# Single-head attention block with layer norms and a router-scaled feed-forward layer

A Trainium2 kernel in raw Bass for eight cores, and a series of changes to it. Each change is traced through the code, then its result is given.

Each core computes 2048 query rows against 4096 keys. It first forms the products `am` and `bm` of the projection weights, normalises `x` into `xn`, and keeps a transposed copy in `xnT`. Code for 16 query tiles, partly a loop and partly unrolled, then computes scores in four chunks with a chunk-wise softmax, the context, the output projection and two layer norms. Four groups of 512 rows follow through `ffn1`, `router`, `ffn2` and `finish_y`. SBUF buffers share bytes by fixed offsets (`R1`, `R2`, `T1`, `T2`, `AM`, `BM`, `ST`). `Queues` puts each instruction on one engine's list, and every order between engines is a semaphore count passed in `after`, where `None` entries are dropped.

## The inputs

The reference program's inputs, by name, type and shape, before any split over the cores:

~~~text
L0_attn_x: float32 [4, 4096, 1024]
L0_attn_W_qkv: float32 [3072, 1024]
L0_attn_W_out: float32 [1024, 1024]
L0_ffn_router_w: float32 [1024, 8]
L0_ffn_w1: float32 [1024, 4096]
L0_ffn_b1: float32 [4096]
L0_ffn_w2: float32 [4096, 1024]
L0_ffn_b2: float32 [1024]
~~~

## The kernel

This version passes the check below.

~~~python
import numpy as np
import ml_dtypes
import concourse.bass as bass
import concourse.mybir as mybir
from concourse.bass_utils import run_bass_kernel_spmd
F32 = mybir.dt.float32
BF16 = mybir.dt.bfloat16
AF = mybir.ActivationFunctionType
ALU = mybir.AluOpType
AX = mybir.AxisListType.X
H = 1024
HC = 8
TQ = 2048
NQT = 16
NQG = 4
TKV = 4096
NKT = 32
FF = 4096
NFC = 32
NTP = 16
ENGINES = ("sync", "gpsimd", "vector", "scalar", "tensor")
SEM_OF = {"vector": "vS", "scalar": "sS", "tensor": "tS", "gpsimd": "gS"}
RING = {"sync": ("ySy", 16), "gpsimd": ("yGp", 24)}
SEM_NAMES = (["vS", "sS", "tS", "gS"]
             + [f"ySy{i}" for i in range(16)]
             + [f"yGp{i}" for i in range(24)])
class Queues:
    def __init__(self):
        self.items = {e: [] for e in ENGINES}
        self.count = {n: 0 for n in SEM_NAMES}
        self.issued = {"sync": 0, "gpsimd": 0}
    def put(self, eng, fn, after=(), sig=True):
        name = SEM_OF[eng] if sig else None
        if sig:
            self.count[name] += 1
        self.items[eng].append((tuple(t for t in after if t), fn, name, 1))
        return (name, self.count[name]) if sig else None
    def dma(self, eng, fn, after=()):
        base, size = RING[eng]
        k = self.issued[eng]
        self.issued[eng] += 1
        name = f"{base}{k % size}"
        turn = [(name, self.count[name])] if self.count[name] else []
        self.count[name] += 16
        self.items[eng].append((tuple(t for t in after if t) + tuple(turn),
                                fn, name, 16))
        return (name, self.count[name])
    def now(self, eng):
        n = SEM_OF[eng]
        return (n, self.count[n]) if self.count[n] else None
    def emit(self, block, sems):
        for eng in ENGINES:
            def body(e, items=self.items[eng]):
                seen = {}
                for after, fn, name, inc in items:
                    for s, v in after:
                        if v > seen.get(s, 0):
                            e.wait_ge(sems[s], v)
                            seen[s] = v
                    ins = fn(e)
                    if name is not None:
                        ins.then_inc(sems[name], inc)
            getattr(block, eng)(body)
def build_program():
    nc = bass.Bass("TRN2", target_bir_lowering=False)
    def dram(name, shape, dt, kind="ExternalInput"):
        return nc.dram_tensor(name, shape, dt, kind=kind).ap()
    xo = dram("xo", [TQ, H], F32)
    xr = dram("xr", [TQ, H], F32)
    wq = dram("wq", [H, H], F32)
    wk = dram("wk", [H, H], F32)
    wv = dram("wv", [H, H], F32)
    wo = dram("wo", [H, H], F32)
    w1 = dram("w1", [H, FF], F32)
    w2 = dram("w2", [FF, H], F32)
    b1r = dram("b1r", [128, 32], F32)
    b2t = dram("b2t", [128, H], F32)
    rwr = dram("rwr", [128, 64], F32)
    idb = dram("idb", [128, 128], BF16)
    y = dram("y", [TQ, H], F32, "ExternalOutput")
    qs = dram("qs", [NQT, 128, H], BF16, "Internal")
    x2s = dram("x2s", [NQT, 128, H], F32, "Internal")
    xns = dram("xns", [TQ, H], BF16, "Internal")
    Q = Queues()
    V = lambda fn, after=(), sig=True: Q.put("vector", fn, after, sig)
    A = lambda fn, after=(), sig=True: Q.put("scalar", fn, after, sig)
    G = lambda fn, after=(), sig=True: Q.put("gpsimd", fn, after, sig)
    DS = lambda o, i, after=(): Q.dma(
        "sync", lambda e, o=o, i=i: e.dma_start(o, i), after)
    DG = lambda o, i, after=(): Q.dma(
        "gpsimd", lambda e, o=o, i=i: e.dma_start(o, i), after)
    DT = lambda o, i, after=(): Q.dma(
        "sync", lambda e, o=o, i=i: e.dma_start_transpose(o, i), after)
    def MM(o, l, m, first, last, after=(), sig=False):
        return Q.put("tensor", lambda e, o=o, l=l, m=m, f=first, s=last:
                     e.matmul(o, l, m, start=f, stop=s), after, sig)
    def TP(o, i, after=(), sig=False):
        return Q.put("tensor", lambda e, o=o, i=i:
                     e.transpose(o, i, ident[:, :]), after, sig)
    KB = 1024
    arena = nc.alloc_sbuf_tensor("arena", [128, 212800], mybir.dt.uint8)
    base = nc.sbuf_base - 212800
    def at(name, cols, dt, off):
        return nc.alloc_sbuf_tensor_at(name, [128, cols], dt,
                                       offset=base + off)
    R1, R2 = 0, 64 * KB
    T1, T2, AM, BM = 128 * KB, 144 * KB, 160 * KB, 176 * KB
    ST, QT, SM = 192 * KB, 200 * KB, 204 * KB
    xnT = at("xnT", HC * TKV, BF16, R1)
    w1b = at("w1b", HC * FF, BF16, R1)
    xn = at("xn", NKT * H, BF16, R2)
    w2b = at("w2b", NFC * H, BF16, R2)
    wqb = at("wqb", HC * H, BF16, T1)
    wkb = at("wkb", HC * H, BF16, T2)
    wvb = at("wvb", HC * H, BF16, T1)
    wob = at("wob", HC * H, BF16, T2)
    am = at("am", HC * H, BF16, AM)
    bm = at("bm", HC * H, BF16, AM)
    qst = [at(f"qst{n}", 4 * H, BF16, o)
           for n, o in enumerate((ST, BM, BM + 8 * KB))]
    pb = [at(f"pb{p}", TKV, BF16, T1 + p * 8 * KB) for p in range(2)]
    pT = [at(f"pT{p}", NKT * 128, BF16, T2 + p * 8 * KB) for p in range(2)]
    xf = [at(f"xf{p}", H, F32, BM + p * 4 * KB) for p in range(3)]
    xnb = [at(f"xnb{p}", H, BF16, BM + 12 * KB + p * 2 * KB) for p in range(2)]
    ub = [at(f"ub{p}", H, BF16, ST + p * 2 * KB) for p in range(2)]
    uT = [at(f"uT{p}", H, BF16, ST + 4 * KB + p * 2 * KB) for p in range(2)]
    qt = [at(f"qt{p}", H, BF16, QT + p * 2 * KB) for p in range(2)]
    x2T = [at(f"x2T{p}", HC * 512, BF16, T1 + p * 8 * KB) for p in range(2)]
    h1 = [at("h1a", 16 * 512, BF16, T2), at("h1b", 16 * 512, BF16, AM)]
    x2r = [at(f"x2r{p}", H, F32, BM + p * 4 * KB) for p in range(2)]
    yt = [at(f"yt{p}", H, F32, BM + 8 * KB + p * 4 * KB) for p in range(2)]
    b2b = at("b2b", H, F32, ST)
    small = [SM]
    def sm(name, cols, dt=F32):
        t = at(name, cols, dt, small[0])
        small[0] += (cols * (4 if dt is F32 else 2) + 31) // 32 * 32
        assert small[0] <= 212800
        return t
    ident = sm("ident", 128, BF16)
    eps = sm("eps", 1)
    mhalf = sm("mhalf", 1)
    b1f = sm("b1f", 32)
    rwb = sm("rwb", 64, BF16)
    st = sm("st", 4 * 12)
    mva = sm("mva", 2 * NKT)
    rsa = sm("rsa", NKT)
    nma = sm("nma", NKT)
    nmx = sm("nmx", 8)
    lsm = sm("lsm", 8)
    esm = sm("esm", 8)
    cfs = sm("cfs", 8)
    lws = sm("lws", 8)
    nmi = sm("nmi", 2)
    lsu = sm("lsu", 2)
    lin = sm("lin", 2)
    st1 = sm("st1", 2 * 12)
    st2 = sm("st2", 2 * 12)
    mv1 = sm("mv1", 2 * 2)
    mv2 = sm("mv2", 2 * 2)
    rs1 = sm("rs1", 2)
    rs2 = sm("rs2", 2)
    nm1 = sm("nm1", 2)
    nm2 = sm("nm2", 2)
    rl = sm("rl", 32)
    rmx = sm("rmx", 4)
    rex = sm("rex", 32)
    rsu = sm("rsu", 4)
    rt8 = sm("rt8", 32)
    rw4 = sm("rw4", 8)
    sc = sm("sc", 2 * 4)
    s2 = sm("s2", 2 * 4)
    ve = sm("ve", 2)
    sr = sm("sr", 2)
    pAll = nc.alloc_psum_tensor("pAll", [128, 4096], F32)
    bank = [pAll[:, b * 512:(b + 1) * 512] for b in range(8)]
    pair = [pAll[:, b * 1024:(b + 1) * 1024] for b in range(4)]
    tbank = [pAll[:, b * 512:(b + 1) * 512].bitcast(BF16) for b in range(8)]
    t_eps = V(lambda e: e.memset(eps[:, :], 1e-5))
    t_mh = V(lambda e: e.memset(mhalf[:, :], -0.5))
    t_tab = A(lambda e: e.activation(rex[:, 0:1], eps[:, 0:1], AF.Ln),
              [t_eps])
    t_q, t_k, t_x = [], [[], []], []
    def fetch_x(t, after=()):
        src = xo if t < NQT else xr
        row = (t % NQT) * 128
        t_x.append(DG(xn[:, t * H:(t + 1) * H], src[row:row + 128, :], after))
    t_id = DS(ident[:, :], idb[:, :])
    t_b1 = DS(b1f[:, :], b1r[:, :])
    def fetch_k(c, half):
        row = slice(c * 128, (c + 1) * 128)
        k = slice(half * 512, (half + 1) * 512)
        t_k[half].append(DG(wkb[:, c * H + half * 512:c * H + half * 512 + 512],
                            wk[row, k]))
    for c in range(HC):
        t_q.append(DG(wqb[:, c * H:(c + 1) * H],
                      wq[c * 128:(c + 1) * 128, :]))
        fetch_k(c, c // 4)
        if c == 3:
            for n in range(4):
                fetch_k(n, 1)
    for c in range(4, HC):
        if c == 7:
            fetch_x(1)
        fetch_k(c, 0)
        if c == 4:
            fetch_x(0)
    for t in range(2, NQT):
        fetch_x(t)
    t_xT = [None] * NKT
    def keys(t):
        return xnT[:, t * H:(t + 1) * H].rearrange("p (c k) -> p c k", c=HC)
    def keys4(t, c, n=4):
        return xnT[:, t * H:(t + n) * H].rearrange(
            "p (t c k) -> p c t k", t=n, c=HC)[:, c]
    t_ln = [None] * NKT
    t_rs = {}
    units = [[t] for t in range(12)] + [[t, t + 1] for t in range(12, NKT, 2)]
    def columns(u, buf):
        t = units[u]
        return buf[:, t[0]:t[-1] + 1]
    def moments(u):
        t = units[u]
        return mva[:, 2 * t[0]:2 * t[-1] + 2].rearrange("p (t k) -> p t k",
                                                        k=2)
    def stats_x(u):
        agg = []
        for t in units[u]:
            s = (t % 4) * 12
            xt = xn[:, t * H:(t + 1) * H]
            a = V(lambda e, s=s, xt=xt: e.bn_stats(st[:, s:s + 6],
                                                   xt[:, 0:512]), [t_x[t]])
            b = V(lambda e, s=s, xt=xt: e.bn_stats(st[:, s + 6:s + 12],
                                                   xt[:, 512:1024]))
            agg.append(V(lambda e, s=s, t=t: e.bn_aggr(
                mva[:, 2 * t:2 * t + 2], st[:, s:s + 12]), [a, b]))
        mv, r = moments(u), columns(u, rsa)
        a = A(lambda e: e.activation(r, mv[:, :, 1], AF.Ln, bias=eps[:, 0:1]),
              agg + [t_eps])
        t_rs[u] = A(lambda e: e.activation(r, r, AF.Exp, scale=-0.5), [a])
    def apply_x(u):
        mv, r, m = moments(u), columns(u, rsa), columns(u, nma)
        a = V(lambda e: e.scalar_tensor_tensor(m, mv[:, :, 0], -1.0, r,
                                               ALU.mult, ALU.mult), [t_rs[u]])
        for t in units[u]:
            xt = xn[:, t * H:(t + 1) * H]
            t_ln[t] = V(lambda e, xt=xt, t=t: e.tensor_scalar(
                xt, xt, rsa[:, t:t + 1], nma[:, t:t + 1], ALU.mult, ALU.add),
                [a])
            if t >= NTP:
                t_xT[t] = DT(keys(t), xt, [t_ln[t]])
    units_done = [0]
    applied = [0]
    def norm_apply():
        if applied[0] < units_done[0]:
            apply_x(applied[0])
            applied[0] += 1
    def norm_next():
        u = units_done[0]
        stats_x(u)
        if applied[0] < u:
            norm_apply()
        units_done[0] += 1
    free = {}
    def transpose_x(t):
        b = 6 + t % 2
        for j in range(HC):
            tok = TP(tbank[b][:, j * 128:(j + 1) * 128],
                     xn[:, t * H + j * 128:t * H + (j + 1) * 128],
                     [t_ln[t], t_id, free[b]] if j == 0 else (), j == HC - 1)
        dst = keys(t)
        src = tbank[b].rearrange("p (c t) -> p c t", c=HC)
        t_xT[t] = free[b] = A(lambda e: e.copy(dst, src), [tok])
    t_am = [[None] * HC, [None] * HC]
    part = [at(f"part{i}", 512, F32, R2 + 32 * KB + i * 2 * KB)
            for i in range(HC)]
    rest = [at(f"rest{i}", 512, F32, R2 + 48 * KB + i * 2 * KB)
            for i in range(4)]
    t_part = [None] * HC
    def am_step(i, half, c, b, first, last, aft):
        return MM(bank[b], wqb[:, c * H + i * 128:c * H + (i + 1) * 128],
                  wkb[:, c * H + half * 512:c * H + (half + 1) * 512],
                  first, last, aft, last)
    def scaled(eng, o, b, tok):
        if eng == "act":
            return A(lambda e: e.mul(o, bank[b], 0.03125), [tok])
        return V(lambda e: e.tensor_scalar(o, bank[b], 0.03125, None,
                                           ALU.mult), [tok])
    def am_cols(i, half):
        return am[:, i * H + half * 512:i * H + (half + 1) * 512]
    for c in range(4):
        for i in range(HC):
            tok = am_step(i, 0, c, i, c == 0, c == 3,
                          [t_q[c], t_k[0][c]] if i == 0 else ())
            if c == 3:
                t_part[i] = free[i] = scaled("dve" if i % 2 else "act",
                                             part[i][:, :], i, tok)
    for rows in (range(4), range(4, HC)):
        for c in range(4):
            for i in rows:
                aft = [t_k[1][c]] if i == 0 else []
                if c == 0:
                    aft.append(free[i])
                am_step(i, 1, c, i, c == 0, False, aft)
    for c in range(4, HC):
        for i in range(HC):
            tok = am_step(i, 1, c, i, False, c == HC - 1,
                          [t_q[c], t_k[1][c]] if i == 0 else ())
            if c == HC - 1:
                t_am[1][i] = free[i] = scaled("dve" if i % 2 else "act",
                                              am_cols(i, 1), i, tok)
    norm_next()
    last_bank = (0, 1, 2, 3, 4, 5, 7, 6)
    t_last = [None] * HC
    def last_step(i, c):
        aft = [t_k[0][c]] if i == 0 else []
        if c == 4:
            aft.append(free[last_bank[i]])
        t_last[i] = am_step(i, 0, c, last_bank[i], c == 4, c == HC - 1, aft)
    def last_out(i):
        b, o, p = last_bank[i], am_cols(i, 0), part[i][:, :]
        if i % 2 == 0:
            t_am[0][i] = free[b] = V(lambda e: e.scalar_tensor_tensor(
                o, bank[b], 0.03125, p, ALU.mult, ALU.add),
                [t_last[i], t_part[i]])
        else:
            r = rest[i // 2][:, :]
            free[b] = scaled("act", r, b, t_last[i])
            t_am[0][i] = G(lambda e: e.tensor_tensor(o, r, p, ALU.add),
                           [free[b], t_part[i]])
    for c in range(4, 7):
        for i in range(7):
            last_step(i, c)
    norm_apply()
    transpose_x(0)
    norm_next()
    for i in range(7):
        last_step(i, 7)
        if i == 0:
            last_out(0)
            norm_apply()
    for c in range(4, HC):
        last_step(7, c)
    t_amm = t_last[7]
    for i in (1, 6, 3, 2, 5, 4, 7):
        last_out(i)
    t_v, t_o = [], []
    for c in range(0, HC, 2):
        t_v.append(DG(
            wvb[:, c * H:(c + 2) * H].rearrange("p (c o) -> p c o", c=2),
            wv[c * 128:(c + 2) * 128, :].rearrange("(c p) o -> p c o", p=128),
            [t_amm]))
        t_o.append(DG(
            wob[:, c * H:(c + 2) * H].rearrange("p (c o) -> p c o", c=2),
            wo[c * 128:(c + 2) * 128, :].rearrange("(c p) o -> p c o", p=128),
            [t_amm]))
    for t in range(NQT, NKT):
        fetch_x(t, t_am[0] if t == NQT else ())
    t_rw = DG(rwb[:, :], rwr[:, :])
    t_qt, t_s = {}, {}
    def load_q(i):
        t_qt[i] = DS(qt[i % 2][:, :], qs[i],
                     [t_qs[i], t_s.get((i - 2, 3))])
    t_qs = [None] * NQT
    rot = [0]
    def next_free():
        b = rot[0] % 6
        rot[0] += 1
        return b
    def q_part(g, j, b, t0, n):
        for i in range(HC):
            aft = []
            if i == 0:
                aft = t_xT[4 * g + t0:4 * g + t0 + n]
                if t0 == 0:
                    aft.append(free[b])
            if g == 0 and t0 == 0 and j % 4 == 0:
                aft.append(t_am[j // 4][i])
            tok = MM(bank[b][:, t0 * 128:(t0 + n) * 128],
                     am[:, i * H + j * 128:i * H + (j + 1) * 128],
                     keys4(4 * g + t0, i, n),
                     i == 0, i == HC - 1, aft, i == HC - 1)
        return tok
    def q_out(g, j, b, tok, toks):
        o = qst[g % 3][:, :].rearrange("p (k j t) -> p k j t", k=4,
                                       j=HC)[:, :, j]
        s = bank[b].rearrange("p (k t) -> p k t", k=4)
        war = t_qs[4 * (g - 3)] if g >= 3 else None
        free[b] = A(lambda e: e.copy(o, s), [tok, war])
        toks.append(free[b])
    t_qo = []
    def store_q(g):
        d = DS(qs[4 * g:4 * g + 4].rearrange("k p f -> p k f"),
               qst[g % 3][:, :].rearrange("p (k f) -> p k f", k=4), t_qo[g])
        for k in range(4):
            t_qs[4 * g + k] = d
    t_bm = []
    def form_b(n):
        hc, half = n // 2, n % 2
        b = next_free()
        for c in range(HC):
            aft = [free[b]] if c == 0 else []
            if n == 0:
                aft += [t_v[c // 2], t_o[c // 2]]
            tok = MM(bank[b], wvb[:, c * H + hc * 128:c * H + (hc + 1) * 128],
                     wob[:, c * H + half * 512:c * H + (half + 1) * 512],
                     c == 0, c == HC - 1, aft, c == HC - 1)
        o = bm[:, hc * H + half * 512:hc * H + (half + 1) * 512]
        free[b] = A(lambda e: e.copy(o, bank[b]), [tok])
        t_bm.append(free[b])
    norm_at = {1: (0, 2, 5, 7), 3: (6,)}
    for g in range(NQG):
        toks = []
        if g == 0:
            first = [(4, 0), (5, 1), (6, 3), (7, 2), (0, 4), (1, 5)]
            for j, b in first[:2]:
                q_part(0, j, b, 0, 1)
            transpose_x(1)
            for j, b in first[2:4]:
                q_part(0, j, b, 0, 1)
            norm_next()
            norm_next()
            norm_apply()
            for j, b in first[:4]:
                q_part(0, j, b, 1, 1)
            q_part(0, 0, 4, 0, 2)
            transpose_x(2)
            q_part(0, 1, 5, 0, 2)
            transpose_x(3)
            norm_next()
            for j, b in first:
                q_part(0, j, b, 2, 1)
            norm_next()
            done = []
            for n, (j, b) in enumerate(first):
                done.append((j, b, q_part(0, j, b, 3, 1)))
                if n == 1:
                    q_out(0, *done[0], toks)
                    q_out(0, *done[1], toks)
                    norm_next()
                    transpose_x(4)
            norm_next()
            transpose_x(5)
            for d in done[2:4]:
                q_out(0, *d, toks)
            done.append((2, 0, q_part(0, 2, 0, 0, 4)))
            transpose_x(6)
            norm_next()
            q_part(0, 3, 1, 0, 2)
            transpose_x(7)
            done.append((3, 1, q_part(0, 3, 1, 2, 2)))
            for d in done[4:]:
                q_out(0, *d, toks)
            norm_next()
            rot[0] = 2
        if g == 2:
            norm_apply()
        for j in range(HC if g else 0):
            if j in norm_at.get(g, ()):
                norm_next()
            b = next_free()
            q_out(g, j, b, q_part(g, j, b, 0, 4), toks)
            if g < 3 and j in (0, 2, 4, 6):
                transpose_x(4 * (g + 1) + j // 2)
        t_qo.append(toks)
        if g == 0:
            store_q(0)
        if g == 1:
            load_q(0)
            load_q(1)
    rot[0] = 2
    for n in range(16):
        if n in (1, 3, 6, 8, 11, 13, 15):
            norm_next()
        form_b(n)
    norm_apply()
    t_bmm = Q.now("tensor")
    for g in (3, 1, 2):
        store_q(g)
    t_xf = {}
    t_exp, t_cf, t_resc, t_pT = {}, {}, {}, {}
    t_rows = []
    t_ctx, t_ub, t_uT, t_out = {}, {}, {}, {}
    t_x2, t_x2s, t_xnb, t_xns = {}, {}, {}, {}
    t_rstd = {}
    pair_free = {p: [free[2 * p], free[2 * p + 1]] for p in range(4)}
    out_free = []
    def load_x(i):
        t_xf[i] = DG(xf[i % 3][:, :], xo[i * 128:(i + 1) * 128, :],
                     [t_x2s.get(i - 3), t_xnb.get(i - 3), t_qs[4], t_qs[8]])
    def scores(i, c, pr=None):
        p = i % 2
        wide = i == NQT - 1 and c == 2
        if pr is None:
            pr = 3 if wide else c % 2
        aft = [t_qt[i]] + (out_free if wide else pair_free[pr])
        if i == 0:
            aft = aft + t_xT[8 * c:8 * c + 8]
        for j in range(HC):
            for hf in range(2):
                k = c * 1024 + hf * 512
                tok = MM(bank[2 * pr + hf], qt[p][:, j * 128:(j + 1) * 128],
                         keys4(k // 128, j),
                         j == 0, j == HC - 1,
                         aft if j == 0 and hf == 0 else (),
                         j == HC - 1 and hf == 1)
        t_s[(i, c)] = tok
        n = nmx[:, p * 4 + c:p * 4 + c + 1]
        mx = V(lambda e: e.tensor_reduce(n, pair[pr], AX, ALU.max,
                                         negate=True),
               [tok, t_cf.get(i - 2)])
        o = pb[p][:, c * 1024:(c + 1) * 1024]
        l = lsm[:, p * 4 + c:p * 4 + c + 1]
        t_exp[(i, c)] = A(
            lambda e: e.activation(o, pair[pr], AF.Exp, bias=n, accum_out=l),
            [mx, t_bmm, t_cf.get(i - 2), t_pT.get(i - 2)])
        pair_free[pr] = [t_exp[(i, c)]]
        if wide:
            out_free[:] = [t_exp[(i, c)]]
    def softmax_tail(i):
        p = i % 2
        sl = slice(p * 4, p * 4 + 4)
        nm_, l_, e_, c_, w_ = (x[:, sl] for x in (nmx, lsm, esm, cfs, lws))
        mi, su, li = (x[:, p:p + 1] for x in (nmi, lsu, lin))
        a = V(lambda e: e.tensor_reduce(mi, nm_, AX, ALU.min),
              [t_exp[(i, 3)]])
        a = A(lambda e: e.activation(e_, nm_, AF.Exp, bias=mi, scale=-1.0),
              [a])
        a = V(lambda e: e.tensor_tensor(w_, e_, l_, ALU.mult), [a])
        a = V(lambda e: e.reduce_sum(su, w_, axis=AX), [a])
        a = V(lambda e: e.reciprocal(li, su), [a])
        t_cf[i] = V(lambda e: e.tensor_scalar(c_, e_, li, None, ALU.mult),
                    [a])
    def rescale(i):
        p = i % 2
        t_resc[i] = []
        for c in range(4):
            o = pb[p][:, c * 1024:(c + 1) * 1024]
            t_resc[i].append(V(lambda e, o=o, c=c: e.tensor_scalar(
                o, o, cfs[:, p * 4 + c:p * 4 + c + 1], None, ALU.mult),
                [t_cf[i]]))
    def transpose_p(i):
        p = i % 2
        t_pT[i] = DT(pT[p][:, :].rearrange("p (b q) -> p b q", q=128),
                     pb[p][:, :], t_resc[i] + [t_ctx.get(i - 2), t_bmm])
    def context(i):
        p = i % 2
        for kb in range(NKT):
            for hf in range(2):
                aft = []
                if hf == 0 and kb == 0:
                    aft = [t_pT[i], t_ub.get(i - 1)]
                    if i == 0:
                        aft += pair_free[2]
                tok = MM(bank[4 + hf], pT[p][:, kb * 128:(kb + 1) * 128],
                         xn[:, kb * H + hf * 512:kb * H + (hf + 1) * 512],
                         kb == 0, kb == NKT - 1, aft,
                         hf == 1 and (kb == NKT - 1 or
                                      i == NQT - 1 and kb % 4 == 3))
                if i == NQT - 1 and hf == 1 and kb % 4 == 3:
                    t_rows.append(tok)
        t_ctx[i] = tok
    def copy_u(i):
        o = ub[i % 2][:, :]
        t_ub[i] = A(lambda e: e.copy(o, pair[2]),
                    [t_ctx[i], t_uT.get(i - 2), t_qs[NQT - 1]])
    def transpose_u(i):
        p = i % 2
        t_uT[i] = DT(uT[p][:, :].rearrange("p (b q) -> p b q", q=128),
                     ub[p][:, :], [t_ub[i], t_out.get(i - 2)])
    def out_proj(i):
        p = i % 2
        for j in range(HC):
            for hf in range(2):
                aft = []
                if j == 0 and hf == 0:
                    aft = [t_uT[i]] + out_free
                    if i == 0:
                        aft += t_bm
                tok = MM(bank[6 + hf], uT[p][:, j * 128:(j + 1) * 128],
                         bm[:, j * H + hf * 512:j * H + (hf + 1) * 512],
                         j == 0, j == HC - 1, aft, j == HC - 1 and hf == 1)
        t_out[i] = tok
    def rstd_gp(i, mv, r, after):
        p = i % 2
        a = V(lambda e: e.tensor_scalar(ve[:, p:p + 1],
                                        mv[:, 2 * p + 1:2 * p + 2], 1e-5,
                                        None, ALU.add), after)
        return G(lambda e: e.tensor_tensor(r, ve[:, p:p + 1], mhalf[:, :],
                                           ALU.pow), [a, t_mh])
    def norm_small(i, src, stt, mv, rs, nm, after):
        p = i % 2
        s = p * 12
        a = V(lambda e: e.bn_stats(stt[:, s:s + 6], src[:, 0:512]), after)
        b = V(lambda e: e.bn_stats(stt[:, s + 6:s + 12], src[:, 512:1024]))
        a = V(lambda e: e.bn_aggr(mv[:, 2 * p:2 * p + 2], stt[:, s:s + 12]),
              [a, b])
        r = rs[:, p:p + 1]
        if i >= NQT - 3:
            a = rstd_gp(i, mv, r, [a])
        else:
            a = A(lambda e: e.activation(r, mv[:, 2 * p + 1:2 * p + 2], AF.Ln,
                                         bias=eps[:, 0:1]), [a])
            a = A(lambda e: e.activation(r, r, AF.Exp, scale=-0.5), [a])
        return V(lambda e: e.scalar_tensor_tensor(
            nm[:, p:p + 1], mv[:, 2 * p:2 * p + 1], -1.0, r,
            ALU.mult, ALU.mult), [a])
    def finish_a(i):
        p = i % 2
        x = xf[i % 3][:, :]
        a = norm_small(i, pair[3], st1, mv1, rs1, nm1, [t_out[i]])
        if i >= NQT - 3:
            a = V(lambda e: e.tensor_scalar(x, x, nm1[:, p:p + 1], None,
                                            ALU.add), [a, t_xf[i]])
        else:
            a = A(lambda e: e.activation(x, x, AF.Identity,
                                         bias=nm1[:, p:p + 1]),
                  [a, t_xf[i]])
        t_x2[i] = V(lambda e: e.scalar_tensor_tensor(
            x, pair[3], rs1[:, p:p + 1], x, ALU.mult, ALU.add), [a])
        out_free[:] = [t_x2[i]]
        t_x2s[i] = DG(x2s[i], x, [t_x2[i]])
    def finish_b(i):
        p = i % 2
        x = xf[i % 3][:, :]
        o = xnb[p][:, :]
        a = norm_small(i, x, st2, mv2, rs2, nm2, [t_x2[i]])
        if i >= NQT - 3:
            t_xnb[i] = V(lambda e: e.tensor_scalar(
                o, x, rs2[:, p:p + 1], nm2[:, p:p + 1], ALU.mult, ALU.add),
                [a, t_xns.get(i - 2)])
        else:
            t_xnb[i] = A(lambda e: e.activation(
                o, x, AF.Identity, bias=nm2[:, p:p + 1],
                scale=rs2[:, p:p + 1]), [a, t_xns.get(i - 2)])
        t_xns[i] = DG(xns[i * 128:(i + 1) * 128, :], o, [t_xnb[i]])
    t_x2T, t_w1, t_w2, t_f1 = {}, [], [], {}
    def load_x2T(g):
        war = [t_pT[NQT - 2 + g]] + t_w2[5:6] if g < 2 else [t_f1[(g - 2, NFC - 1)]]
        t_x2T[g] = DT(x2T[g % 2][:, :].rearrange("p (c t) -> p c t", t=512),
                      xns[g * 512:(g + 1) * 512, :],
                      [t_xns[4 * g + k] for k in range(4)] + war)
    def load_w1(n, after):
        t_w1.append(DG(
            w1b[:, n * 4096:(n + 1) * 4096].rearrange(
                "p (c f) -> p c f", c=HC),
            w1[:, n * 512:(n + 1) * 512].rearrange("(c p) f -> p c f", p=128),
            [t_s[(NQT - 1, n // 2)], after]))
    def load_w2():
        for n in range(8):
            t_w2.append(DG(
                w2b[:, n * 4 * H:(n + 1) * 4 * H].rearrange(
                    "p (c o) -> p c o", c=4),
                w2[n * 512:(n + 1) * 512, :].rearrange("(c p) o -> p c o",
                                                       p=128),
                [t_rows[n]]))
    load_x(0)
    load_x(1)
    scores(0, 0, 0)
    scores(0, 1, 1)
    scores(0, 2, 3)
    scores(1, 0, 2)
    scores(0, 3, 0)
    load_q(2)
    load_x(2)
    softmax_tail(0)
    rescale(0)
    transpose_p(0)
    scores(1, 1, 1)
    scores(1, 2, 3)
    scores(1, 3, 2)
    out_free[:] = pair_free[3]
    softmax_tail(1)
    rescale(1)
    scores(2, 0)
    scores(2, 1)
    context(0)
    transpose_p(1)
    for i in range(1, NQT - 3):
        copy_u(i - 1)
        transpose_u(i - 1)
        if i > 1:
            scores(i + 1, 0)
            scores(i + 1, 1)
        scores(i + 1, 2)
        if i == 1:
            scores(i + 1, 3)
        out_proj(i - 1)
        finish_a(i - 1)
        if i > 1:
            scores(i + 1, 3)
        load_q(i + 2)
        finish_b(i - 1)
        load_x(i + 2)
        softmax_tail(i + 1)
        rescale(i + 1)
        context(i)
        transpose_p(i + 1)
    t_h1, t_f2, t_y, t_ys, t_x2r, t_s2 = ({} for _ in range(6))
    f_free = {}
    o_free = {}
    t_b2 = None
    slot = [0]
    def next_bank():
        b = slot[0] % 4
        slot[0] += 1
        return b
    def ffn1(g, fc):
        b = next_bank()
        aft = [f_free[b], t_w1[fc // 4], t_x2T[g]]
        for j in range(HC):
            f = fc // 4 * 4096 + j * 512 + fc % 4 * 128
            tok = MM(bank[b], w1b[:, f:f + 128],
                     x2T[g % 2][:, j * 512:(j + 1) * 512],
                     j == 0, j == HC - 1, aft if j == 0 else (), j == HC - 1)
        t_f1[(g, fc)] = tok
        return lambda: gelu(g, fc, b, tok)
    def gelu(g, fc, b, tok):
        o = h1[fc // 16][:, (fc % 16) * 512:(fc % 16 + 1) * 512]
        war = []
        if g == 0:
            war = [t_ctx[NQT - 2] if fc < 8 else t_ctx[NQT - 1]
                   if fc < 16 else t_out[NQT - 1]]
        f_free[b] = t_h1[(g, fc)] = A(
            lambda e: e.activation(o, bank[b], AF.Gelu_apprx_tanh,
                                   bias=b1f[:, fc:fc + 1]),
            [tok, t_b1] + war)
    def router(g):
        q = g % 2
        b = next_bank()
        for k in range(4):
            for j in range(HC):
                tok = MM(bank[b][:, k * 8:(k + 1) * 8],
                         x2T[q][:, j * 512 + k * 128:j * 512 + (k + 1) * 128],
                         rwb[:, j * 8:(j + 1) * 8], j == 0, j == HC - 1,
                         [f_free[b], t_rw] if k == 0 and j == 0 else (),
                         k == 3 and j == HC - 1)
        v4 = lambda x: x.rearrange("p (t k) -> p t k", k=8)
        wide = lambda x: x.unsqueeze(2).to_broadcast([128, 4, 8])
        lg, ex = v4(rl[:, :]), v4(rex[:, :])
        a = V(lambda e: e.tensor_reduce(rmx[:, :], v4(bank[b][:, 0:32]), AX,
                                        ALU.max), [tok, t_s2.get(g - 1)])
        a = V(lambda e: e.tensor_tensor(lg, v4(bank[b][:, 0:32]),
                                        wide(rmx[:, :]), ALU.subtract), [a])
        f_free[b] = a
        a = A(lambda e: e.activation(rex[:, :], rl[:, :], AF.Exp),
              [a, t_tab])
        a = V(lambda e: e.tensor_reduce(rsu[:, :], ex, AX, ALU.add), [a])
        a = V(lambda e: e.reciprocal(rsu[:, :], rsu[:, :]), [a])
        a = V(lambda e: e.tensor_tensor(lg, ex, wide(rsu[:, :]), ALU.mult),
              [a])
        tops = []
        for k in range(4):
            tops.append(V(lambda e, k=k: e.max(rt8[:, k * 8:(k + 1) * 8],
                                               rl[:, k * 8:(k + 1) * 8]), [a]))
        t8 = v4(rt8[:, :])
        a = V(lambda e: e.tensor_tensor(rsu[:, :], t8[:, :, 0], t8[:, :, 1],
                                        ALU.add), tops)
        a = V(lambda e: e.reciprocal(rsu[:, :], rsu[:, :]), [a])
        a0 = V(lambda e: e.tensor_tensor(rw4[:, 0:4], t8[:, :, 0], rsu[:, :],
                                         ALU.mult), [a])
        a1 = V(lambda e: e.tensor_tensor(rw4[:, 4:8], t8[:, :, 1], rsu[:, :],
                                         ALU.mult), [a])
        s = sc[:, q * 4:(q + 1) * 4]
        z = s2[:, q * 4:(q + 1) * 4]
        a = V(lambda e: e.tensor_tensor(s, rw4[:, 0:4], rw4[:, 4:8], ALU.add),
              [a0, a1])
        t_s2[g] = V(lambda e: e.tensor_tensor(z, s, s, ALU.mult), [a])
    def ffn2_part(g, k, pr, fc, hf):
        aft = [t_h1[(g, fc)]]
        if g == 0:
            aft.append(t_w2[fc // 4])
        if fc == 0:
            aft.append(o_free.get(pr))
            if pr < 2:
                aft += [f_free[2 * pr], f_free[2 * pr + 1]]
        l = h1[fc // 16][:, (fc % 16) * 512 + k * 128:
                         (fc % 16) * 512 + (k + 1) * 128]
        return MM(bank[2 * pr + hf], l,
                  w2b[:, fc * H + hf * 512:fc * H + (hf + 1) * 512],
                  fc == 0, fc == NFC - 1, aft, fc == NFC - 1)
    def ffn2(g, ks, fcs=range(NFC)):
        for fc in fcs:
            for k in ks:
                pr = pair_of(g, k)
                for hf in range(2):
                    t_f2[(4 * g + k, hf)] = ffn2_part(g, k, pr, fc, hf)
    def pair_of(g, k):
        return k if g == 0 else 2 + k % 2
    def ffn2_last(cuts, banks):
        pieces = []
        for c0, c1, b in zip(cuts[:-1], cuts[1:], banks):
            o = bank[b][:, 0:c1 - c0]
            for fc in range(NFC):
                f = (fc % 16) * 512 + 384
                tok = MM(o, h1[fc // 16][:, f:f + 128],
                         w2b[:, fc * H + c0:fc * H + c1],
                         fc == 0, fc == NFC - 1,
                         [t_h1[(3, fc)], o_free[b // 2]], fc == NFC - 1)
            pieces.append((slice(c0, c1), o, tok))
        return pieces
    def load_x2r(t):
        war = [t_y.get(t - 2)]
        if t < 2:
            war += [t_x2s[13 + x] for x in range(3)] + [t_xnb[15]]
        t_x2r[t] = DG(x2r[t % 2][:, :], x2s[t], war + [t_x2s[t]])
    def finish_y(g, k, pr, pieces=None):
        t = 4 * g + k
        p = t % 2
        x, o = x2r[p], yt[p]
        sd, s, w = st1, p * 12, 512
        if pieces:
            sd, s, w = st, 0, 256
        parts = pieces or [(slice(0, 1024), pair[pr], t_f2[(t, 1)])]
        war = [t_x2s[15], t_xns[15], t_xns[14]] if t < 2 else t_ys[t - 2]
        st_done = []
        for c, acc, done in parts:
            a = V(lambda e, c=c, acc=acc: e.tensor_tensor(
                o[:, c], acc, b2b[:, c], ALU.add), [done, t_b2] + war)
            for h in range(c.start // w, c.stop // w):
                st_done.append(V(lambda e, h=h: e.bn_stats(
                    sd[:, s + 6 * h:s + 6 * h + 6],
                    o[:, h * w:(h + 1) * w]), [a]))
        o_free[pr] = a
        if pr < 2:
            f_free[2 * pr] = f_free[2 * pr + 1] = a
        a = V(lambda e: e.bn_aggr(mv1[:, 2 * p:2 * p + 2],
                                  sd[:, s:s + 6 * H // w]), st_done)
        a0 = a
        mean, var = mv1[:, 2 * p:2 * p + 1], mv1[:, 2 * p + 1:2 * p + 2]
        q = (g % 2) * 4 + k
        v_, r_, n_ = (x_[:, p:p + 1] for x_ in (ve, sr, nm1))
        a = V(lambda e: e.tensor_scalar(v_, var, s2[:, q:q + 1], 1e-5,
                                        ALU.mult, ALU.add), [a, t_s2[g]])
        a = G(lambda e: e.tensor_tensor(rs1[:, p:p + 1], v_, mhalf[:, :],
                                        ALU.pow), [a, t_mh])
        centred = []
        if pieces:
            centred = [V(lambda e, c=c: e.tensor_scalar(
                o[:, c], o[:, c], mean, None, ALU.subtract), [a0])
                for c in (slice(0, 512), slice(512, 1024))]
        a = V(lambda e: e.tensor_scalar(r_, rs1[:, p:p + 1], sc[:, q:q + 1],
                                        None, ALU.mult), [a])
        if not centred:
            t_n = V(lambda e: e.scalar_tensor_tensor(
                n_, mean, -1.0, r_, ALU.mult, ALU.mult), [a])
            a = A(lambda e: e.activation(x[:, :], x[:, :], AF.Identity,
                                         bias=n_), [t_n, t_x2r[t]])
        t_ys[t] = []
        for c, acc, done in parts:
            t_y[t] = V(lambda e, c=c: e.scalar_tensor_tensor(
                o[:, c], o[:, c], r_, x[:, c], ALU.mult, ALU.add),
                [a, t_x2r[t]] + centred)
            t_ys[t].append(DS(y[t * 128:(t + 1) * 128, c], o[:, c],
                              [t_y[t]]))
    e = NQT - 1
    copy_u(e - 3)
    transpose_u(e - 3)
    load_q(e)
    for c in range(4):
        scores(e - 1, c)
    softmax_tail(e - 1)
    rescale(e - 1)
    transpose_p(e - 1)
    load_x2T(0)
    for c in range(4):
        scores(e, c)
    f_free = {b: t_exp[(e, 3)] for b in range(4)}
    softmax_tail(e)
    rescale(e)
    context(e - 2)
    copy_u(e - 2)
    transpose_u(e - 2)
    transpose_p(e)
    for n in range(2):
        load_w1(n, t_pT[e - 1])
    out_proj(e - 3)
    finish_a(e - 3)
    finish_b(e - 3)
    for n in range(2, 8):
        load_w1(n, t_pT[e])
    context(e - 1)
    copy_u(e - 1)
    transpose_u(e - 1)
    out_proj(e - 2)
    finish_a(e - 2)
    finish_b(e - 2)
    load_x(e)
    for fc in range(6):
        ffn1(0, fc)()
    context(NQT - 1)
    load_w2()
    copy_u(NQT - 1)
    transpose_u(NQT - 1)
    out_proj(NQT - 2)
    finish_a(NQT - 2)
    finish_b(NQT - 2)
    for fc in range(6, 16):
        ffn1(0, fc)()
    held = [ffn1(0, fc) for fc in (16, 17, 18)]
    out_proj(NQT - 1)
    for h in held:
        h()
    finish_a(NQT - 1)
    finish_b(NQT - 1)
    t_b2 = DS(b2b[:, :], b2t[:, :], [t_out[NQT - 1], t_uT[NQT - 1]])
    o_free = {2: t_ub[NQT - 1], 3: t_x2[NQT - 1]}
    for g in range(4):
        if g + 1 < 4:
            load_x2T(g + 1)
        when = 29 if g == 0 else 22
        for fc in range(19 if g == 0 else 0, when):
            ffn1(g, fc)()
            if g == 1 and fc in (3, 7):
                finish_y(0, 2 + fc // 4, 2 + fc // 4)
        router(g)
        for fc in range(when, NFC):
            ffn1(g, fc)()
        load_x2r(4 * g)
        load_x2r(4 * g + 1)
        if g == 0:
            ffn2(0, (2, 3, 0, 1), range(24))
            for k in range(4):
                ffn2(0, (k,), range(24, NFC))
            for k in range(2):
                finish_y(0, k, k)
                load_x2r(k + 2)
            continue
        for k in range(4):
            pr = pair_of(g, k)
            if g == 3 and k == 3:
                finish_y(g, k, pr, ffn2_last((0, 512, 768, 1024), (6, 7, 4)))
            else:
                ffn2(g, (k,))
                finish_y(g, k, pr)
            if k < 2:
                load_x2r(4 * g + k + 2)
    ends = [(n, v) for n, v in Q.count.items() if n[0] == "y" and v]
    Q.put("sync", lambda e: e.nop(), ends, sig=False)
    sems = {n: nc.alloc_semaphore(n) for n in SEM_NAMES}
    with nc.Block("init") as b0:
        for n, eng in enumerate(ENGINES):
            def clear(e, own=SEM_NAMES[n::len(ENGINES)]):
                for s in own:
                    e.sem_clear(sems[s])
            getattr(b0, eng)(clear)
    with nc.Block() as block:
        Q.emit(block, sems)
    return nc
def _prep_inputs(L0_attn_x, L0_attn_W_qkv, L0_attn_W_out, L0_ffn_router_w,
                 L0_ffn_w1, L0_ffn_b1, L0_ffn_w2, L0_ffn_b2):
    f32 = np.float32
    x = np.ascontiguousarray(np.asarray(L0_attn_x, dtype=f32))
    Wqkv = np.asarray(L0_attn_W_qkv, dtype=f32)
    Wout = np.asarray(L0_attn_W_out, dtype=f32)
    rw = np.asarray(L0_ffn_router_w, dtype=f32)
    w1 = np.ascontiguousarray(np.asarray(L0_ffn_w1, dtype=f32))
    w2 = np.ascontiguousarray(np.asarray(L0_ffn_w2, dtype=f32))
    b1 = np.asarray(L0_ffn_b1, dtype=f32)
    b2 = np.asarray(L0_ffn_b2, dtype=f32)
    wq_ = np.ascontiguousarray(Wqkv[0::3, :])
    wk_ = np.ascontiguousarray(Wqkv[1::3, :])
    wv_ = np.ascontiguousarray(Wqkv[2::3, :])
    wo_ = np.ascontiguousarray(Wout.T)
    b1r = np.ascontiguousarray(b1.reshape(32, 128).T)
    b2t = np.ascontiguousarray(np.broadcast_to(b2, (128, H)))
    rwr = np.ascontiguousarray(rw.reshape(8, 128, 8).transpose(1, 0, 2)
                               .reshape(128, 64))
    idb = np.eye(128, dtype=ml_dtypes.bfloat16)
    shared = dict(wq=wq_, wk=wk_, wv=wv_, wo=wo_, w1=w1, w2=w2,
                  b1r=b1r, b2t=b2t, rwr=rwr, idb=idb)
    in_maps = []
    for c in range(8):
        b, h = c // 2, c % 2
        m = dict(shared)
        m["xo"] = np.ascontiguousarray(x[b, h * TQ:(h + 1) * TQ, :])
        m["xr"] = np.ascontiguousarray(x[b, (1 - h) * TQ:(2 - h) * TQ, :])
        in_maps.append(m)
    return in_maps
def kernel(L0_attn_x, L0_attn_W_qkv, L0_attn_W_out, L0_ffn_router_w,
           L0_ffn_w1, L0_ffn_b1, L0_ffn_w2, L0_ffn_b2):
    in_maps = _prep_inputs(L0_attn_x, L0_attn_W_qkv, L0_attn_W_out,
                           L0_ffn_router_w, L0_ffn_w1, L0_ffn_b1,
                           L0_ffn_w2, L0_ffn_b2)
    nc = build_program()
    res = run_bass_kernel_spmd(nc, in_maps, core_ids=list(range(8)))
    out = np.empty((4, 4096, 1024), dtype=np.float32)
    for c in range(8):
        b, h = c // 2, c % 2
        out[b, h * TQ:(h + 1) * TQ, :] = res.results[c]["y"]
    return out
~~~

## The check

Each version is built for the chip and then run in the instruction-level simulator with its race detector on. The run must end, and the outputs must be finite and agree with the reference within bounds. A version can fail by a data race (a PSUM bank conflict among them), a semaphore race, a deadlock, NaN or inf, wrong values, a read of memory that it has not written, or a refusal by the build. The simulator fills memory that was never written with NaN and refuses most reads of bytes that still belong to an earlier tile.

## Change 1, to the kernel above

~~~diff
--- before.py
+++ after.py
@@ -261,20 +261,28 @@
             norm_apply()
         units_done[0] += 1
     free = {}
-    def transpose_x(t):
+    t_half = {}
+    def transpose_x(t, halves=False):
         b = 6 + t % 2
         for j in range(HC):
             tok = TP(tbank[b][:, j * 128:(j + 1) * 128],
                      xn[:, t * H + j * 128:t * H + (j + 1) * 128],
-                     [t_ln[t], t_id, free[b]] if j == 0 else (), j == HC - 1)
+                     [t_ln[t], t_id, free[b]] if j == 0 else (),
+                     j == HC - 1)
         dst = keys(t)
         src = tbank[b].rearrange("p (c t) -> p c t", c=HC)
-        t_xT[t] = free[b] = A(lambda e: e.copy(dst, src), [tok])
+        if halves:
+            t_half[t] = A(lambda e: e.copy(dst[:, 0:4], src[:, 0:4]),
+                          [tok])
+            t_xT[t] = free[b] = A(lambda e: e.copy(dst[:, 4:8], src[:, 4:8]),
+                                  [tok])
+        else:
+            t_xT[t] = free[b] = A(lambda e: e.copy(dst, src), [tok])
     t_am = [[None] * HC, [None] * HC]
     part = [at(f"part{i}", 512, F32, R2 + 32 * KB + i * 2 * KB)
             for i in range(HC)]
     rest = [at(f"rest{i}", 512, F32, R2 + 48 * KB + i * 2 * KB)
-            for i in range(4)]
+            for i in range(5)]
     t_part = [None] * HC
     def am_step(i, half, c, b, first, last, aft):
         return MM(bank[b], wqb[:, c * H + i * 128:c * H + (i + 1) * 128],
@@ -318,12 +326,12 @@
         t_last[i] = am_step(i, 0, c, last_bank[i], c == 4, c == HC - 1, aft)
     def last_out(i):
         b, o, p = last_bank[i], am_cols(i, 0), part[i][:, :]
-        if i % 2 == 0:
+        if i in (0, 2, 6):
             t_am[0][i] = free[b] = V(lambda e: e.scalar_tensor_tensor(
                 o, bank[b], 0.03125, p, ALU.mult, ALU.add),
                 [t_last[i], t_part[i]])
         else:
-            r = rest[i // 2][:, :]
+            r = rest[i // 2 if i % 2 else 4][:, :]
             free[b] = scaled("act", r, b, t_last[i])
             t_am[0][i] = G(lambda e: e.tensor_tensor(o, r, p, ALU.add),
                            [free[b], t_part[i]])
@@ -369,10 +377,13 @@
     def q_part(g, j, b, t0, n):
         for i in range(HC):
             aft = []
+            rows = range(4 * g + t0, 4 * g + t0 + n)
             if i == 0:
-                aft = t_xT[4 * g + t0:4 * g + t0 + n]
+                aft = [t_half.get(t, t_xT[t]) for t in rows]
                 if t0 == 0:
                     aft.append(free[b])
+            elif i == 4:
+                aft = [t_xT[t] for t in rows if t in t_half]
             if g == 0 and t0 == 0 and j % 4 == 0:
                 aft.append(t_am[j // 4][i])
             tok = MM(bank[b][:, t0 * 128:(t0 + n) * 128],
@@ -405,7 +416,7 @@
                      wob[:, c * H + half * 512:c * H + (half + 1) * 512],
                      c == 0, c == HC - 1, aft, c == HC - 1)
         o = bm[:, hc * H + half * 512:hc * H + (half + 1) * 512]
-        free[b] = A(lambda e: e.copy(o, bank[b]), [tok])
+        free[b] = A(lambda e: e.copy(o, bank[b]), [tok, t_qs[4], t_qs[8]])
         t_bm.append(free[b])
     norm_at = {1: (0, 2, 5, 7), 3: (6,)}
     for g in range(NQG):
~~~

The change adds an unused `halves` path to `transpose_x`, makes `q_part` consult `t_half`, sends `last_out(4)` through ScalarE, GpSimd and a fifth `rest` buffer, and adds two waits to `form_b`. Two things are to be checked: whether `rest[4]` is read before `fetch_x` refills its bytes, and whether every `q_part` read of `am` ends before `form_b` writes `bm` over it.

`rest[4]` starts at `R2 + 48 * KB + i * 2 * KB` with `i` equal to 4, which is the 2 KB of `xn` tile 28. ScalarE fills it through `scaled("act", r, b, t_last[i])`. GpSimd reads it in `e.tensor_tensor(o, r, p, ALU.add)` after `free[b]`, which yields `t_am[0][4]`. `fetch_x(16)` waits on the gpsimd queue for all eight tokens of `t_am[0]`, and `fetch_x(28)` is issued later from that queue. The read has ended before the refill starts.

`form_b` writes `bm` from ScalarE after `tok`, its own eighth matmul. `t_qs[4]` and `t_qs[8]` are still `None` there, because only `store_q(0)` has been called, so the two added waits order nothing. The Trainium skill (TensorE: Matmul & The Clock Gate) states that matmuls complete in program order. Every `q_part` stands before `form_b` on the tensor queue, so `tok` covers each read of `am`.

No call passes `halves`, so `t_half` stays empty and `t_half.get(t, t_xT[t])` returns the full-copy token.

Verdict: it passes the check.

Result: the version passed the check.

## Change 2, on top of change 1

~~~diff
--- before.py
+++ after.py
@@ -264,16 +264,18 @@
     t_half = {}
     def transpose_x(t, halves=False):
         b = 6 + t % 2
+        toks = []
         for j in range(HC):
             tok = TP(tbank[b][:, j * 128:(j + 1) * 128],
                      xn[:, t * H + j * 128:t * H + (j + 1) * 128],
                      [t_ln[t], t_id, free[b]] if j == 0 else (),
-                     j == HC - 1)
+                     j == HC - 1 or halves and j == 3)
+            toks.append(tok)
         dst = keys(t)
         src = tbank[b].rearrange("p (c t) -> p c t", c=HC)
         if halves:
             t_half[t] = A(lambda e: e.copy(dst[:, 0:4], src[:, 0:4]),
-                          [tok])
+                          [toks[3]])
             t_xT[t] = free[b] = A(lambda e: e.copy(dst[:, 4:8], src[:, 4:8]),
                                   [tok])
         else:
@@ -416,7 +418,7 @@
                      wob[:, c * H + half * 512:c * H + (half + 1) * 512],
                      c == 0, c == HC - 1, aft, c == HC - 1)
         o = bm[:, hc * H + half * 512:hc * H + (half + 1) * 512]
-        free[b] = A(lambda e: e.copy(o, bank[b]), [tok, t_qs[4], t_qs[8]])
+        free[b] = A(lambda e: e.copy(o, bank[b]), [tok])
         t_bm.append(free[b])
     norm_at = {1: (0, 2, 5, 7), 3: (6,)}
     for g in range(NQG):
@@ -425,7 +427,7 @@
             first = [(4, 0), (5, 1), (6, 3), (7, 2), (0, 4), (1, 5)]
             for j, b in first[:2]:
                 q_part(0, j, b, 0, 1)
-            transpose_x(1)
+            transpose_x(1, True)
             for j, b in first[2:4]:
                 q_part(0, j, b, 0, 1)
             norm_next()
@@ -457,7 +459,7 @@
             transpose_x(6)
             norm_next()
             q_part(0, 3, 1, 0, 2)
-            transpose_x(7)
+            transpose_x(7, True)
             done.append((3, 1, q_part(0, 3, 1, 2, 2)))
             for d in done[4:]:
                 q_out(0, *d, toks)
~~~

The change signals the fourth transpose in `transpose_x`, starts the first half-copy on it for tiles 1 and 7, and drops two waits from `form_b`. Two things are to be checked: whether `q_part` reads each half of `keys(t)` only after its copy, and whether ScalarE's read of `tbank[b]` is kept apart from the transposes that write that bank.

`keys(t)` holds eight chunks of 128 columns, and the matmul with index `i` in `q_part` reads chunk `i`. At `i == 0` it waits for `t_half`, whose copy writes chunks 0 to 3. At `i == 4` it waits for `t_xT`, whose copy writes chunks 4 to 7. Each half is written before it is read. The waits dropped from `form_b` held `None`, since `store_q(1)` and `store_q(2)` come after that loop.

For tile 1, `b = 6 + t % 2` gives bank 7. Eight transposes each write 128 bf16 columns on all 128 partitions, 256 bytes apiece, so together they fill that one 2 KB bank. The first copy reads `src[:, 0:4]` and waits for `toks[3]`, the fourth transpose. Transposes with `j` from 4 to 7 follow on the tensor queue with empty wait lists, so they can write bank 7 while ScalarE reads it.

The columns are disjoint, but the Trainium skill (PSUM — Partial Sum Buffer) states that two engines in one bank and quadrant collide whatever bytes they touch. No wait orders this pair.

Verdict: it fails with a data race.

Result: the version failed with a data race.

~~~text
PsumBankConflict: PSUM bank conflict (core 0): Activation READ(pAll) and the earlier PE WRITE(pAll) both use PSUM bank 7, partitions 0-31, and nothing orders them: the earlier instruction is PE instruction #160 and engine Activation is only synchronized with PE instructions through #156. Two engines may not access one 2048-byte PSUM bank within the same 32-partition quadrant at the same time, reads included and whether or not their bytes overlap (here partitions 0-127 on PE and 0-127 on Activation): the bank is one single-ported RAM per partition and the hardware does not arbitrate. On trn2 the NEFF runs to completion and NRT reports TRAINIUM_NC_ERROR_TYPE_PSUM_COLLISION (NRT_EXEC_COMPLETED_WITH_ERR, code 1004), a colliding read can return corrupted data and a colliding Activation or DVE write is mostly dropped; measured for every pairing of a PE write, an Activation read or write and a DVE read or write in one block, clean across quadrants and across banks. Order the two with a semaphore wait, or put them on different banks. (neuron-cc's scheduler fences such pairs, in a pass concourse does not run; Tile serializes the accesses to each PSUM bank.)
[cut]
~~~

## Change 3, on top of change 1

~~~diff
--- before.py
+++ after.py
@@ -17,7 +17,7 @@
 NKT = 32
 FF = 4096
 NFC = 32
-NTP = 16
+NTP = 18
 ENGINES = ("sync", "gpsimd", "vector", "scalar", "tensor")
 SEM_OF = {"vector": "vS", "scalar": "sS", "tensor": "tS", "gpsimd": "gS"}
 RING = {"sync": ("ySy", 16), "gpsimd": ("yGp", 24)}
@@ -115,7 +115,7 @@
     wvb = at("wvb", HC * H, BF16, T1)
     wob = at("wob", HC * H, BF16, T2)
     am = at("am", HC * H, BF16, AM)
-    bm = at("bm", HC * H, BF16, AM)
+    bm = at("bm", HC * H, BF16, BM)
     qst = [at(f"qst{n}", 4 * H, BF16, o)
            for n, o in enumerate((ST, BM, BM + 8 * KB))]
     pb = [at(f"pb{p}", TKV, BF16, T1 + p * 8 * KB) for p in range(2)]
@@ -416,7 +416,7 @@
                      wob[:, c * H + half * 512:c * H + (half + 1) * 512],
                      c == 0, c == HC - 1, aft, c == HC - 1)
         o = bm[:, hc * H + half * 512:hc * H + (half + 1) * 512]
-        free[b] = A(lambda e: e.copy(o, bank[b]), [tok, t_qs[4], t_qs[8]])
+        free[b] = A(lambda e: e.copy(o, bank[b]), [tok])
         t_bm.append(free[b])
     norm_at = {1: (0, 2, 5, 7), 3: (6,)}
     for g in range(NQG):
@@ -425,7 +425,7 @@
             first = [(4, 0), (5, 1), (6, 3), (7, 2), (0, 4), (1, 5)]
             for j, b in first[:2]:
                 q_part(0, j, b, 0, 1)
-            transpose_x(1)
+            transpose_x(1, True)
             for j, b in first[2:4]:
                 q_part(0, j, b, 0, 1)
             norm_next()
@@ -457,7 +457,7 @@
             transpose_x(6)
             norm_next()
             q_part(0, 3, 1, 0, 2)
-            transpose_x(7)
+            transpose_x(7, True)
             done.append((3, 1, q_part(0, 3, 1, 2, 2)))
             for d in done[4:]:
                 q_out(0, *d, toks)
~~~

The change raises `NTP` to 18, places `bm` at `BM`, drops the `t_qs` waits from `form_b`, and requests split copies for tiles 1 and 7. Two things are to be checked: whether tiles 16 and 17 are written into `xnT` before `scores` reads them, and whether `bm` shares no live bytes with `qst[1]`, `qst[2]`, `xf` and `xnb`.

`apply_x` issues `t_xT[t] = DT(keys(t), xt, [t_ln[t]])` only under `if t >= NTP:`, which now begins at tile 18. The other writer, `transpose_x`, is called for tile 0 before the group loop, for tiles 1 to 7 in group 0 and, through `transpose_x(4 * (g + 1) + j // 2)`, for tiles 8 to 15 in groups 1 and 2. Tiles 16 and 17 have no writer. `t_xT[16]` and `t_xT[17]` stay `None` and drop out of every wait list.

`scores(0, 2, 3)` computes `k = c * 1024 + hf * 512`, which is 2048 for `hf` 0, so `keys4(k // 128, j)` streams tiles 16 to 19. Of the tiles from 16 to 23, its wait list names the transposes of 18 to 23 only. Half of the columns of that matmul were never written.

`bm` at `BM` is a second fault, because its 16 KB cover `qst[1]`, `qst[2]`, `xf` and `xnb`. `store_q(1)` stands on sync behind the transposes of tiles 18 to 31. The matmul waits neither for those beyond tile 23 nor for `store_q(1)` or `store_q(2)`, so nothing keeps it from meeting the unwritten keys first.

Verdict: it reads memory that it has not written, or goes out of bounds.

Result: the version read memory that it had not written, or went out of bounds.

~~~text
RuntimeError: Attempt to read data for sbuf tensor xnT_43 (id: 7) accessed memory that's partially uninitialized
~~~

## Change 4, to the kernel above

~~~diff
--- before.py
+++ after.py
@@ -115,7 +115,7 @@
     wvb = at("wvb", HC * H, BF16, T1)
     wob = at("wob", HC * H, BF16, T2)
     am = at("am", HC * H, BF16, AM)
-    bm = at("bm", HC * H, BF16, AM)
+    bm = at("bm", HC * H, BF16, BM)
     qst = [at(f"qst{n}", 4 * H, BF16, o)
            for n, o in enumerate((ST, BM, BM + 8 * KB))]
     pb = [at(f"pb{p}", TKV, BF16, T1 + p * 8 * KB) for p in range(2)]
~~~

The change moves `bm` from offset `AM` to offset `BM` and leaves every wait as it was. Two things are to be checked: whether `store_q` has read `qst[1]` and `qst[2]` before `form_b` writes `bm`, and whether `bm` keeps its contents until the last `out_proj` while `xf` and `xnb` are in use.

`qst[1]` lies at `BM` and `qst[2]` at `BM + 8 * KB`, 8 KB each, and `bm` now covers both. `form_b(n)` writes 1 KB of `bm` per call from ScalarE, and its copy waits only for `[tok]`. `store_q(1)` is queued on sync after the transposes of tiles 16 to 31. The last of these waits for `t_ln[31]`, which follows `t_rs[21]`.

`norm_next` at `n` equal to 15 puts that `Exp` on ScalarE behind the copies of `form_b(0)` to `form_b(14)`. Every ScalarE instruction adds 1 to `sS`, so the count of `t_rs[21]` includes all 15 copies. When `store_q(1)` is issued, the whole of `qst[1]` holds `bm` values, as do at least 7 KB of `qst[2]`. The store reads bytes that now belong to `bm`, and `qs` would receive them in place of the queries.

A second fault follows: `load_x(0)` writes `xf[0]` over the first 4 KB of `bm` before `out_proj` is finished with it. `load_x` waits for `t_qs[4]` and `t_qs[8]`, the completions of these two stores, so the stores meet their fault first.

Verdict: it reads memory that it has not written, or goes out of bounds.

Result: the version read memory that it had not written, or went out of bounds.

~~~text
RuntimeError: Attempt to read data for sbuf tensor qst1_54 (id: 18) accessed memory that's potentially conflicting with
  - bm_52 (line 104, 
~~~

## Change 5, on top of change 1

~~~diff
--- before.py
+++ after.py
@@ -171,6 +171,7 @@
     s2 = sm("s2", 2 * 4)
     ve = sm("ve", 2)
     sr = sm("sr", 2)
+    lnw = sm("lnw", 1)
     pAll = nc.alloc_psum_tensor("pAll", [128, 4096], F32)
     bank = [pAll[:, b * 512:(b + 1) * 512] for b in range(8)]
     pair = [pAll[:, b * 1024:(b + 1) * 1024] for b in range(4)]
@@ -264,6 +265,7 @@
     t_half = {}
     def transpose_x(t, halves=False):
         b = 6 + t % 2
+        toks = []
         for j in range(HC):
             tok = TP(tbank[b][:, j * 128:(j + 1) * 128],
                      xn[:, t * H + j * 128:t * H + (j + 1) * 128],
@@ -416,7 +418,7 @@
                      wob[:, c * H + half * 512:c * H + (half + 1) * 512],
                      c == 0, c == HC - 1, aft, c == HC - 1)
         o = bm[:, hc * H + half * 512:hc * H + (half + 1) * 512]
-        free[b] = A(lambda e: e.copy(o, bank[b]), [tok, t_qs[4], t_qs[8]])
+        free[b] = A(lambda e: e.copy(o, bank[b]), [tok])
         t_bm.append(free[b])
     norm_at = {1: (0, 2, 5, 7), 3: (6,)}
     for g in range(NQG):
@@ -425,7 +427,7 @@
             first = [(4, 0), (5, 1), (6, 3), (7, 2), (0, 4), (1, 5)]
             for j, b in first[:2]:
                 q_part(0, j, b, 0, 1)
-            transpose_x(1)
+            transpose_x(1, True)
             for j, b in first[2:4]:
                 q_part(0, j, b, 0, 1)
             norm_next()
@@ -457,7 +459,7 @@
             transpose_x(6)
             norm_next()
             q_part(0, 3, 1, 0, 2)
-            transpose_x(7)
+            transpose_x(7, True)
             done.append((3, 1, q_part(0, 3, 1, 2, 2)))
             for d in done[4:]:
                 q_out(0, *d, toks)
@@ -840,17 +842,24 @@
         mean, var = mv1[:, 2 * p:2 * p + 1], mv1[:, 2 * p + 1:2 * p + 2]
         q = (g % 2) * 4 + k
         v_, r_, n_ = (x_[:, p:p + 1] for x_ in (ve, sr, nm1))
-        a = V(lambda e: e.tensor_scalar(v_, var, s2[:, q:q + 1], 1e-5,
-                                        ALU.mult, ALU.add), [a, t_s2[g]])
-        a = G(lambda e: e.tensor_tensor(rs1[:, p:p + 1], v_, mhalf[:, :],
-                                        ALU.pow), [a, t_mh])
         centred = []
         if pieces:
+            a = A(lambda e: e.activation(v_, var, AF.Ln, bias=eps[:, 0:1],
+                                         scale=s2[:, q:q + 1]),
+                  [a, t_s2[g], t_lnw])
+            a = A(lambda e: e.activation(r_, v_, AF.Exp, scale=-0.5,
+                                         bias=lnw[:, 0:1]), [a])
             centred = [V(lambda e, c=c: e.tensor_scalar(
                 o[:, c], o[:, c], mean, None, ALU.subtract), [a0])
                 for c in (slice(0, 512), slice(512, 1024))]
-        a = V(lambda e: e.tensor_scalar(r_, rs1[:, p:p + 1], sc[:, q:q + 1],
-                                        None, ALU.mult), [a])
+        else:
+            a = V(lambda e: e.tensor_scalar(v_, var, s2[:, q:q + 1], 1e-5,
+                                            ALU.mult, ALU.add), [a, t_s2[g]])
+            a = G(lambda e: e.tensor_tensor(rs1[:, p:p + 1], v_, mhalf[:, :],
+                                            ALU.pow), [a, t_mh])
+            a = V(lambda e: e.tensor_scalar(r_, rs1[:, p:p + 1],
+                                            sc[:, q:q + 1], None, ALU.mult),
+                  [a])
         if not centred:
             t_n = V(lambda e: e.scalar_tensor_tensor(
                 n_, mean, -1.0, r_, ALU.mult, ALU.mult), [a])
@@ -928,6 +937,11 @@
             ffn1(g, fc)()
         load_x2r(4 * g)
         load_x2r(4 * g + 1)
+        if g == 3:
+            t_lnw = A(lambda e: e.activation(lnw[:, 0:1], s2[:, 7:8], AF.Ln),
+                      [t_s2[3]])
+            t_lnw = V(lambda e: e.tensor_scalar(lnw[:, 0:1], lnw[:, 0:1], 0.5,
+                                                None, ALU.mult), [t_lnw])
         if g == 0:
             ffn2(0, (2, 3, 0, 1), range(24))
             for k in range(4):
~~~

The change computes the final tile's scale with ScalarE `Ln` and `Exp` and a new `lnw`, requests split copies for tiles 1 and 7, and drops two `form_b` waits. Two things are to be checked: whether `lnw` makes `r_` equal `sc` times the inverse root for that tile, and whether ScalarE writes `ve` and `sr` only after their earlier readers finish.

For `g` 3 and `k` 3, `q` is 7, and `router(3)` stores the square of `sc[:, 7]` in `s2[:, 7]`. `lnw` is `Ln` of that column times 0.5, the logarithm of `sc`. ScalarE sets `v_` to `Ln(s2 * var + eps)`, and `r_` to `Exp(-0.5 * v_ + lnw)`, which is `sc` over the root of `s2 * var + 1e-5`, as the vector and GpSimd steps gave. The first `Ln` waits for `t_s2[g]` and `t_lnw`.

Tile 15 uses column 1 of `ve` and `sr`, last used for tile 13. There GpSimd read `ve`, a vector instruction waited for that result, and only vector instructions read `sr`. ScalarE waits for tile 15's `bn_aggr`. Each vector instruction adds 1 to `vS`, so that count includes all of tile 13's vector work. Each closing vector step waits for the `Exp`.

Both split copies wait for `tok`, the eighth transpose, so bank 7 has no writer left, and `q_part` waits for `t_xT` at `i == 4`. The dropped `form_b` waits held `None`.

Verdict: it passes the check.

Result: the version passed the check.

## Change 6, on top of change 1

~~~diff
--- before.py
+++ after.py
@@ -120,15 +120,15 @@
            for n, o in enumerate((ST, BM, BM + 8 * KB))]
     pb = [at(f"pb{p}", TKV, BF16, T1 + p * 8 * KB) for p in range(2)]
     pT = [at(f"pT{p}", NKT * 128, BF16, T2 + p * 8 * KB) for p in range(2)]
-    xf = [at(f"xf{p}", H, F32, BM + p * 4 * KB) for p in range(3)]
-    xnb = [at(f"xnb{p}", H, BF16, BM + 12 * KB + p * 2 * KB) for p in range(2)]
+    xf = [at(f"xf{p}", H, F32, AM + p * 4 * KB) for p in range(3)]
+    xnb = [at(f"xnb{p}", H, BF16, AM + 12 * KB + p * 2 * KB) for p in range(2)]
     ub = [at(f"ub{p}", H, BF16, ST + p * 2 * KB) for p in range(2)]
     uT = [at(f"uT{p}", H, BF16, ST + 4 * KB + p * 2 * KB) for p in range(2)]
     qt = [at(f"qt{p}", H, BF16, QT + p * 2 * KB) for p in range(2)]
     x2T = [at(f"x2T{p}", HC * 512, BF16, T1 + p * 8 * KB) for p in range(2)]
-    h1 = [at("h1a", 16 * 512, BF16, T2), at("h1b", 16 * 512, BF16, AM)]
-    x2r = [at(f"x2r{p}", H, F32, BM + p * 4 * KB) for p in range(2)]
-    yt = [at(f"yt{p}", H, F32, BM + 8 * KB + p * 4 * KB) for p in range(2)]
+    h1 = [at("h1a", 16 * 512, BF16, T2), at("h1b", 16 * 512, BF16, BM)]
+    x2r = [at(f"x2r{p}", H, F32, AM + p * 4 * KB) for p in range(2)]
+    yt = [at(f"yt{p}", H, F32, AM + 8 * KB + p * 4 * KB) for p in range(2)]
     b2b = at("b2b", H, F32, ST)
     small = [SM]
     def sm(name, cols, dt=F32):
@@ -416,7 +416,7 @@
                      wob[:, c * H + half * 512:c * H + (half + 1) * 512],
                      c == 0, c == HC - 1, aft, c == HC - 1)
         o = bm[:, hc * H + half * 512:hc * H + (half + 1) * 512]
-        free[b] = A(lambda e: e.copy(o, bank[b]), [tok, t_qs[4], t_qs[8]])
+        free[b] = A(lambda e: e.copy(o, bank[b]), [tok])
         t_bm.append(free[b])
     norm_at = {1: (0, 2, 5, 7), 3: (6,)}
     for g in range(NQG):
@@ -425,7 +425,7 @@
             first = [(4, 0), (5, 1), (6, 3), (7, 2), (0, 4), (1, 5)]
             for j, b in first[:2]:
                 q_part(0, j, b, 0, 1)
-            transpose_x(1)
+            transpose_x(1, True)
             for j, b in first[2:4]:
                 q_part(0, j, b, 0, 1)
             norm_next()
@@ -457,7 +457,7 @@
             transpose_x(6)
             norm_next()
             q_part(0, 3, 1, 0, 2)
-            transpose_x(7)
+            transpose_x(7, True)
             done.append((3, 1, q_part(0, 3, 1, 2, 2)))
             for d in done[4:]:
                 q_out(0, *d, toks)
~~~

The change moves `xf`, `xnb`, `x2r` and `yt` to `AM` and `h1b` to `BM`, requests split copies for tiles 1 and 7, and drops two `form_b` waits. Two things are to be checked: whether `gelu` writes `h1b` only after all earlier uses of `BM` end, and whether `bm` stays intact until the last `out_proj` reads it.

`h1b` at `BM` is written by `gelu` for `fc` from 16, which in group 0 waits for `t_out[NQT - 1]`. Before that `BM` holds `qst[1]` and `qst[2]`, read by `store_q(1)` and `store_q(2)`. `load_q(4)` and `load_q(8)` wait for those stores, and `scores` for queries 4 and 8 wait for the loads on the tensor queue, ahead of `out_proj(15)`. Every use of `BM` has ended when `h1b` is written.

`bm` still lies at `AM`, where `xf[0]` now takes the first 4 KB, the columns `bm[:, 0:2048]`. `load_x(0)` writes it from gpsimd, waiting for `t_qs[4]` and `t_qs[8]`, which say nothing about readers of `bm`. `out_proj(0)` reads `bm[:, 0:512]` first and waits for `t_uT[0]`, `out_free` and `t_bm`. `t_xf[0]` is waited for only in `finish_a(0)`, behind that projection.

Nothing orders the DMA write of `xf[0]` against the matmul's read of the same bytes. `out_proj(1)` follows `t_x2[0]`, hence `t_xf[0]`, so it multiplies by activation rows where `bm` should stand.

Verdict: it fails with a data race.

Result: the version failed with a data race.

~~~text
RaceCondition: Single-core race (core 0)
READ(bm_52) without proper synchronization with prior op WRITE(xf0_60) that updates yGp17 to 48, but this READ only waited on yGp17 >= 32. The prior op is SDMA packets on SWDGE queue 0 (qPoolDynamic) engines 0,1,2,3,4,5,6,7,8,9,10,11,12,13,14,15 (#65 on engine 0).
Prior Instruction I-721 :  PL DMACopy out=[dt.float32@xf0_60_set:[[1024, 128], [1, 1024]]] in=[dt.float32@xo_set:[[1024, 128], [1, 1024]]] queue=qPoolDynamic mode=Copy oob_is_err=True cce_op=AluOpType.bypass single_packet=False ant_dge_precooked=False  update:S[yGp17]+=16
[cut]
~~~
